# A change to a kernel

A Trainium2 kernel in raw Bass. Each change is traced through the code before it is run; then its result is given, and at the end why.

## The inputs

From the reference program:

~~~python
kernel_name = 'mk_dlrm_tower_d1_rec_r8_282c28'
~~~

The reference program's inputs, by name, type and shape:

~~~text
r_dense_features: float32 [2048, 128]
ids: int32 [2048, 26]
tbl_0: float32 [1250, 128]
tbl_1: float32 [1250, 128]
tbl_2: float32 [125000, 128]
tbl_3: float32 [1000, 128]
tbl_4: float32 [1000, 128]
tbl_5: float32 [1000, 128]
tbl_6: float32 [12500, 128]
tbl_7: float32 [1250, 128]
tbl_8: float32 [1000, 128]
tbl_9: float32 [1250, 128]
tbl_10: float32 [1000, 128]
tbl_11: float32 [1000, 128]
tbl_12: float32 [1250, 128]
tbl_13: float32 [12500, 128]
tbl_14: float32 [1250, 128]
tbl_15: float32 [12500, 128]
tbl_16: float32 [1000, 128]
tbl_17: float32 [1250, 128]
tbl_18: float32 [1000, 128]
tbl_19: float32 [1250, 128]
tbl_20: float32 [12500, 128]
tbl_21: float32 [1000, 128]
tbl_22: float32 [1000, 128]
tbl_23: float32 [12500, 128]
tbl_24: float32 [1250, 128]
tbl_25: float32 [12500, 128]
W_top1: float32 [607, 512]
b_top1: float32 [512]
W_top2: float32 [512, 256]
b_top2: float32 [256]
W_top3: float32 [256, 1]
~~~

## The kernel

This version passes the check below.

~~~python
from contextlib import ExitStack
import numpy as np
import concourse.bass as bass
from concourse import mybir
F32 = mybir.dt.float32
F16 = mybir.dt.float16
BF16 = mybir.dt.bfloat16
I16 = mybir.dt.int16
I32 = mybir.dt.int32
ALU = mybir.AluOpType
ACT = mybir.ActivationFunctionType
B, D, NF = 2048, 128, 27
NE = NF - 1
P = 128
TILES = B // P
SLOTS = 32
NJ = NF - 1
Q, G = 4, P // 4
N1, N2 = 512, 256
VOCAB = [1250, 1250, 125000, 1000, 1000, 1000, 12500, 1250, 1000, 1250, 1000, 1000, 1250, 12500, 1250,
         12500, 1000, 1250, 1000, 1250, 12500, 1000, 1000, 12500, 1250, 12500]
VS = 1000
VC = 8
VPAD = VC * P
NHOT = 8
PER_GROUP = 4
LOOKED = [f for f, v in enumerate(VOCAB) if v == VS][:NHOT]
FETCHED = [f for f in range(NE) if f not in LOOKED]
NFETCH = len(FETCHED)
SLOT_FEATURE = [0] + [f + 1 for f in FETCHED] + [f + 1 for f in LOOKED]
NFIRST = 8
def groups_of(t):
    slots = list(range(1, 1 + NFETCH))
    groups = [slots[a:a + PER_GROUP] for a in range(0, NFETCH, PER_GROUP)]
    if t < 2:
        extra = list(range(1 + NFETCH + NFIRST, NF))
        groups += [extra[a:a + PER_GROUP] for a in range(0, len(extra), PER_GROUP)]
    return groups
GROUPS = [(t, slots) for t in range(TILES) for slots in groups_of(t)]
FIRST = [[t for t, _ in GROUPS].index(t) for t in range(TILES)] + [len(GROUPS)]
PLACES = 13
ROWS_AT = [16 * sum(len(s) for _, s in GROUPS[i % PLACES:i + 1:PLACES]) for i in range(len(GROUPS))]
PER_PAIR = [NFIRST] + [NHOT] * (TILES // 2 - 1)
LOOK_AT = [sum(PER_PAIR[:k]) for k in range(TILES // 2 + 1)]
RING = 4
XT = 4
WIDE = 2 * P
HALVES = 2
ROW = P * NF + SLOTS - NF
BG = G // HALVES
UNITS = 4
UG = G // UNITS
RECTS = []
_at = 0
for _s in range(0, NJ, 3):
    _c = min(3, NJ - _s)
    RECTS.append((_s, _c, min(_s + 3, NJ), _at))
    _at += _c * RECTS[-1][2]
PAIRS = _at
KP = -(-PAIRS // P)
K1, K2 = KP + 1, N1 // P
M1, M2 = N1 // P, N2 // P
LOADS = 5
EARLY = 8
WIDE_PART = 512
DENSE_PARTS = [(j, m) for j in range(EARLY * P // WIDE_PART) for m in range(M1)]
BATCHES = [(t, t + 1) for t in range(0, TILES - 2, 2)] + [(TILES - 2,), (TILES - 1,)]
PARTS = [(0, 1), (2, 3)]
def pair_rows():
    rows = np.full(KP * P, -1, np.int64)
    for s, c, r, off in RECTS:
        for a in range(c):
            for i in range(r):
                j = s + a + 1
                if i < j:
                    x, y = sorted((SLOT_FEATURE[i], SLOT_FEATURE[j]))
                    rows[off + a * r + i] = D + x * NF - x * (x + 1) // 2 + y - x - 1
    return rows
def build(nc, dense_t, ids, ids_hot, tables, hot_tables, w1p, w1a, w1b, b1, w2, b2, w3, out):
    with ExitStack() as ctx:
        def sb(name, shape, dt=F32):
            return ctx.enter_context(nc.sbuf_tensor(name, shape, dt))
        def sem(name):
            return ctx.enter_context(nc.semaphore(name))
        ident = sb("ident", [P, P])
        ids_sb = sb("ids_sb", [P, TILES, NE], I32)
        ids_16 = sb("ids_16", [P, 2, NHOT, WIDE], I16)
        row_of = sb("row_of", [P, VC])
        emb = sb("emb", [P, PLACES, PER_GROUP, D])
        parts = sb("parts", [P, NHOT, 3, VC, D], BF16)
        onehot = sb("onehot", [P, RING, VC, WIDE], BF16)
        xt = sb("xt", [P, XT, ROW])
        stage = emb[:, PLACES - 4:PLACES, :, :].rearrange("p (k c) f d -> p k (c f) d", k=2)
        late = sb("late", [P, NJ * SLOTS + KP * WIDE + M2 * WIDE])
        rest = late[:, 0:2 * VC * D].rearrange("p (k c d) -> p k c d", k=2, c=VC)
        turned = late[:, 0:NJ * SLOTS].rearrange("p (j g) -> p j g", j=NJ)
        pairs_t = late[:, NJ * SLOTS:NJ * SLOTS + KP * WIDE].rearrange("p (c s) -> p c s", c=KP)
        h2 = late[:, NJ * SLOTS + KP * WIDE:].rearrange("p (m s) -> p m s", m=M2)
        dense_sb = sb("dense_sb", [P, B])
        pairs = sb("pairs", [P, 2, KP * P])
        h1 = sb("h1", [P, M1, WIDE])
        y_sb = sb("y_sb", [1, 2, WIDE])
        w1_sb = sb("w1_sb", [P, K1, N1])
        w1b_sb = h1[:, 0:N1 // WIDE, :].rearrange("p m s -> p (m s)")
        dense_1 = sb("dense_1", [P, M1, EARLY * P])
        w2_sb = sb("w2_sb", [P, K2, N2])
        w3_sb = sb("w3_sb", [P, M2])
        b1_sb = sb("b1_sb", [P, M1])
        b2_sb = sb("b2_sb", [P, M2])
        p_fetch = ctx.enter_context(nc.psum_tensor("p_fetch", [P, 2, PER_GROUP, P], F32))
        p_hot = ctx.enter_context(nc.psum_tensor("p_hot", [P, 2, 512], F32))
        pgram = ctx.enter_context(nc.psum_tensor("pgram", [P, HALVES, 512], F32))
        pmix = ctx.enter_context(nc.psum_tensor("pmix", [P, 512], F32))
        ph1 = ctx.enter_context(nc.psum_tensor("ph1", [P, 512], F32))
        ppairs = pmix[:, 0:KP * P].rearrange("p (k s) -> p k s", k=KP)
        s_zero = sem("s_zero")
        s_ident = sem("s_ident")
        s_row_of = sem("s_row_of")
        s_pads = sem("s_pads")
        s_ids = [sem("s_ids_first"), sem("s_ids_rest")]
        s_ids_hot = [sem(f"s_ids_hot{k}") for k in range(2)]
        s_dense = sem("s_dense")
        s_weights = sem("s_weights")
        s_w1ab = sem("s_w1ab")
        s_w1 = sem("s_w1")
        s_part_1 = sem("s_part_1")
        s_dense_1 = sem("s_dense_1")
        s_added = sem("s_added")
        s_stage = [sem(f"s_stage{k}") for k in range(2)]
        s_part = [sem(f"s_part{k}") for k in range(3)]
        s_rest = sem("s_rest")
        s_hot = sem("s_hot")
        s_looked = sem("s_looked")
        s_rows = [sem(f"s_rows{k}") for k in range(PLACES)]
        s_turned = sem("s_turned")
        s_x_fetch = sem("s_x_fetch")
        s_x_hot = sem("s_x_hot")
        s_x_dense = sem("s_x_dense")
        s_gram = sem("s_gram")
        s_flip = sem("s_flip")
        s_pick = [sem("s_pick_dve"), sem("s_pick_act")]
        s_pp = sem("s_pp")
        s_pe = sem("s_pe")
        s_l1 = sem("s_l1")
        s_r1 = sem("s_r1")
        s_l2 = sem("s_l2")
        s_r2 = sem("s_r2")
        s_l3 = sem("s_l3")
        s_y = sem("s_y")
        s_out = [sem("s_out0"), sem("s_out1")]
        block = ctx.enter_context(nc.Block())
        def wait(eng, s, value):
            if value > 0:
                eng.wait_ge(s, value)
        def features(t, first, n):
            rows = xt[:, t % XT, 0:P * NF].rearrange("p (g q f) -> p q g f", q=Q, f=NF)
            return rows[:, :, :, first:first + n]
        def pairs_bank(t):
            return ppairs if t < TILES - 1 else p_fetch[:, len(GROUPS) % 2, 0:KP, :]
        last_ph1 = [p_hot[:, 1, 0:P], p_fetch[:, (len(GROUPS) - 1) % 2, 0, :], p_hot[:, 0, 0:P], ph1[:, 0:P]]
        last_ph2 = [pgram[:, m, 0:P] for m in range(M2)]
        def layer1_bank(b, part):
            return p_hot[:, 0, :] if part == 1 and b == len(BATCHES) - 2 else ph1
        def width(b):
            return P * len(BATCHES[b])
        @block.sync
        def _(sp):
            def load_ids_hot(k):
                if k >= 2:
                    sp.wait_ge(s_hot, LOOK_AT[k - 1])
                sp.dma_start(ids_16[:, k % 2, :, :].rearrange("p n s -> p (n s)"),
                             ids_hot[k:k + 1, :].partition_broadcast(P)).then_inc(s_ids_hot[k % 2], 16)
            def load_table(n):
                if n >= 2:
                    sp.wait_ge(s_rest, n - 1)
                sp.dma_start(stage[:, n % 2, :, :],
                             hot_tables[n].rearrange("(p c) d -> p c d", c=VC)).then_inc(s_stage[n % 2], 16)
            def store(b):
                sp.wait_ge(s_y, b + 1)
                first = P * BATCHES[b][0]
                sp.dma_start(out[first:first + width(b), :].rearrange("s o -> o s"),
                             y_sb[:, b % 2, 0:width(b)]).then_inc(s_out[b % 2], 16)
            sp.dma_start(ids_sb[:, 0, :], ids[:, 0, :]).then_inc(s_ids[0], 16)
            load_table(0)
            load_ids_hot(0)
            load_table(1)
            sp.dma_start(w1_sb[:, KP, :], w1a).then_inc(s_w1ab, 16)
            sp.dma_start(w1b_sb, w1b).then_inc(s_w1ab, 16)
            sp.dma_start(dense_sb[:], dense_t).then_inc(s_dense, 16)
            sp.dma_start(ids_sb[:, 1:TILES, :], ids[:, 1:TILES, :]).then_inc(s_ids[1], 16)
            load_table(2)
            load_table(3)
            load_ids_hot(1)
            for n in range(4, NHOT):
                load_table(n)
            loads = [(w1_sb[:, 0:KP, :], w1p.rearrange("(c p) n -> p c n", p=P)),
                     (w2_sb[:], w2.rearrange("(c p) n -> p c n", p=P)),
                     (w3_sb[:], w3), (b1_sb[:], b1), (b2_sb[:], b2)]
            assert len(loads) == LOADS
            for dst, src in loads:
                sp.dma_start(dst, src).then_inc(s_weights, 16)
            for k in range(2, TILES // 2):
                load_ids_hot(k)
                if k >= 4:
                    store(k - 4)
            for b in range(TILES // 2 - 4, len(BATCHES)):
                store(b)
            for k in range(2):
                sp.wait_ge(s_out[k], 16 * len(BATCHES[k::2]))
        @block.gpsimd
        def _(pool):
            pool.memset(ident[:], 0.0).then_inc(s_zero, 1)
            pool.iota(row_of[:], pattern=[[1, VC]], base=0, channel_multiplier=VC,
                      allow_small_or_imprecise_dtypes=True).then_inc(s_row_of, 1)
            pool.wait_ge(s_zero, 1)
            pool.affine_select(out=ident[:], in_=ident[:], compare_op=ALU.not_equal, fill=1.0, base=0,
                               pattern=[[-1, P]], channel_multiplier=1).then_inc(s_ident, 1)
            def gather(i):
                t, slots = GROUPS[i]
                if i >= PLACES:
                    pool.wait_ge(s_turned, i - PLACES + 1)
                if i == PLACES - 4:
                    pool.wait_ge(s_rest, NHOT)
                for n, slot in enumerate(slots):
                    f = SLOT_FEATURE[slot] - 1
                    pool.indirect_dma_start(
                        out=emb[:, i % PLACES, n, :], out_offset=None, in_=tables[f],
                        in_offset=bass.IndirectOffsetOnAxis(ap=ids_sb[:, t, f:f + 1], axis=0),
                    ).then_inc(s_rows[i % PLACES], 16)
            pool.wait_ge(s_ids[0], 16)
            for i in range(FIRST[1]):
                gather(i)
            pool.wait_ge(s_ids[1], 16)
            for i in range(FIRST[1], len(GROUPS)):
                gather(i)
        @block.tensor
        def _(pe):
            def turn(t, g):
                i = FIRST[t] + g
                pe.wait_ge(s_rows[i % PLACES], ROWS_AT[i])
                wait(pe, s_x_fetch, i - 1)
                for n in range(len(GROUPS[i][1])):
                    last = pe.transpose(p_fetch[:, i % 2, n, :], emb[:, i % PLACES, n, :], ident[:])
                last.then_inc(s_turned, 1)
            def look(k, table, halves=(0, 1)):
                at = LOOK_AT[k] + table
                if 0 in halves:
                    wait(pe, s_x_hot, at - 1)
                    pe.wait_ge(s_hot, at + 1)
                    if k < 2:
                        pe.wait_ge(s_part[2], table + 1)
                products = [(part, v) for part in range(3) for v in range(VC)]
                for half in halves:
                    for part, v in products[12 * half:12 * half + 12]:
                        last = pe.matmul(p_hot[:, at % 2, 0:WIDE], parts[:, table, part, v, :], onehot[:, at % RING, v, :],
                                         start=((part, v) == products[0]), stop=((part, v) == products[-1]))
                if 1 in halves:
                    last.then_inc(s_looked, 1)
            def gram(t, u):
                half = u * HALVES // UNITS
                if u == 0:
                    pe.wait_ge(s_x_fetch, FIRST[t + 1])
                    pe.wait_ge(s_x_hot, LOOK_AT[t // 2 + 1])
                    pe.wait_ge(s_x_dense, t + 1)
                wait(pe, s_flip, HALVES * (t - 1) + half + 1)
                for c in range(u * UG - half * BG, (u + 1) * UG - half * BG):
                    for q in range(Q):
                        first = ((half * BG + c) * Q + q) * NF
                        last = pe.matmul(pgram[SLOTS * q:SLOTS * q + SLOTS, half, c * NJ:c * NJ + NJ],
                                         xt[:, t % XT, first:first + SLOTS], xt[:, t % XT, first + 1:first + NF],
                                         start=True, stop=True)
                last.then_inc(s_gram, 1)
            def turn_pairs(t, b):
                for s in s_pick:
                    pe.wait_ge(s, t + 1)
                wait(pe, s_pe, t)
                if t == 0:
                    pe.wait_ge(s_dense_1, len(DENSE_PARTS))
                if t < TILES - 1:
                    wait(pe, s_y, b)
                else:
                    pe.wait_ge(s_x_fetch, len(GROUPS))
                for c in range(KP):
                    last = pe.transpose(pairs_bank(t)[:, c, :], pairs[:, t % 2, bass.ts(c, P)], ident[:])
                last.then_inc(s_pp, 1)
            def dense_part(i):
                j, m = DENSE_PARTS[i]
                if i == 0:
                    pe.wait_ge(s_dense, 16)
                    pe.wait_ge(s_w1, 1)
                wait(pe, s_dense_1, i - 1)
                pe.matmul((ph1, pmix)[i % 2][:, :], w1_sb[:, KP, bass.ts(m, P)],
                          dense_sb[:, WIDE_PART * j:WIDE_PART * (j + 1)], start=True, stop=True).then_inc(s_part_1, 1)
            def layer1(b, part):
                n = width(b)
                chunks = K1 if BATCHES[b][0] >= EARLY else KP
                pe.wait_ge(s_pe, BATCHES[b][-1] + 1)
                if b < len(BATCHES) - 2 or part == 0:
                    wait(pe, s_r1, 2 * b + part)
                else:
                    pe.wait_ge(s_x_hot, LOOK_AT[-1])
                if (b, part) == (0, 0):
                    pe.wait_ge(s_weights, 16 * LOADS)
                    pe.wait_ge(s_dense_1, len(DENSE_PARTS))
                for at, m in enumerate(PARTS[part]):
                    for c in range(chunks):
                        rhs = pairs_t[:, c, 0:n] if c < KP else dense_sb[:, P * BATCHES[b][0]:P * BATCHES[b][0] + n]
                        last = pe.matmul(layer1_bank(b, part)[:, at * n:at * n + n], w1_sb[:, c, bass.ts(m, P)], rhs,
                                         start=(c == 0), stop=(c == chunks - 1))
                last.then_inc(s_l1, 1)
            def layer2(b):
                n = width(b)
                wait(pe, s_y, b)
                for m in range(M2):
                    for c in range(K2):
                        if m == 0 and c % 2 == 0:
                            pe.wait_ge(s_r1, 2 * b + c // 2 + 1)
                        last = pe.matmul(pmix[:, m * n:m * n + n], w2_sb[:, c, bass.ts(m, P)], h1[:, c, 0:n],
                                         start=(c == 0), stop=(c == K2 - 1))
                last.then_inc(s_l2, 1)
            def layer3(b):
                n = width(b)
                pe.wait_ge(s_r2, b + 1)
                for c in range(M2):
                    last = pe.matmul(pmix[0:1, 0:n], w3_sb[:, c:c + 1], h2[:, c, 0:n], start=(c == 0),
                                     stop=(c == M2 - 1))
                last.then_inc(s_l3, 1)
            def last_layer1_dense():
                pe.wait_ge(s_x_fetch, len(GROUPS))
                pe.wait_ge(s_x_hot, LOOK_AT[-1])
                pe.wait_ge(s_r1, 2 * len(BATCHES) - 2)
                for m in range(M1):
                    pe.matmul(last_ph1[m], w1_sb[:, KP, bass.ts(m, P)], dense_sb[:, B - P:B], start=True, stop=False)
            def last_layers():
                b = len(BATCHES) - 1
                pe.wait_ge(s_pe, TILES)
                for m in range(M1):
                    for c in range(KP):
                        last = pe.matmul(last_ph1[m], w1_sb[:, c, bass.ts(m, P)], pairs_t[:, c, 0:P], start=False,
                                         stop=(c == KP - 1))
                    last.then_inc(s_l1, 1)
                for s in s_pick:
                    pe.wait_ge(s, TILES)
                for m in range(M2):
                    for c in range(K2):
                        if m == 0:
                            pe.wait_ge(s_r1, 2 * b + c + 1)
                        last = pe.matmul(last_ph2[m], w2_sb[:, c, bass.ts(m, P)], h1[:, c, 0:P], start=(c == 0),
                                         stop=(c == K2 - 1))
                    last.then_inc(s_l2, 1)
                pe.wait_ge(s_y, b)
                for c in range(M2):
                    pe.wait_ge(s_r2, b + c + 1)
                    last = pe.matmul(pmix[0:1, 0:P], w3_sb[:, c:c + 1], h2[:, c, 0:P], start=(c == 0), stop=(c == M2 - 1))
                last.then_inc(s_l3, 1)
            pe.wait_ge(s_ident, 1)
            for g in range(FIRST[1]):
                if g < NFIRST:
                    look(0, g)
                turn(0, g)
                dense_part(g)
            for table in range(FIRST[1], NFIRST):
                look(0, table)
                dense_part(table)
            pe.wait_ge(s_pads, 3)
            for t in range(1, TILES - 1):
                k = (t + 1) // 2
                if t % 2 == 1:
                    look(k, 0)
                    turn(t, 0)
                    gram(t - 1, 0)
                    look(k, 1, (0,))
                    gram(t - 1, 1)
                    look(k, 1, (1,))
                    turn(t, 1)
                    gram(t - 1, 2)
                    if t >= 3:
                        layer1((t - 3) // 2, 0)
                    turn(t, 2)
                    gram(t - 1, 3)
                    look(k, 2)
                    turn(t, 3)
                    if t >= 3:
                        layer1((t - 3) // 2, 1)
                    look(k, 3)
                    for g in range(4, FIRST[t + 1] - FIRST[t]):
                        turn(t, g)
                else:
                    look(k, 4)
                    turn(t, 0)
                    gram(t - 1, 0)
                    look(k, 5, (0,))
                    gram(t - 1, 1)
                    look(k, 5, (1,))
                    turn(t, 1)
                    gram(t - 1, 2)
                    if t >= 4:
                        layer2(t // 2 - 2)
                    gram(t - 1, 3)
                    turn(t, 2)
                    if t >= 4:
                        layer3(t // 2 - 2)
                    look(k, 6)
                    turn(t, 3)
                    turn_pairs(t - 2, t // 2 - 1)
                    look(k, 7)
                    turn_pairs(t - 1, t // 2 - 1)
                    turn(t, 4)
            t = TILES - 1
            pair, one, two = len(BATCHES) - 3, len(BATCHES) - 2, len(BATCHES) - 1
            turn(t, 0)
            gram(t - 1, 0)
            gram(t - 1, 1)
            layer1(pair, 0)
            turn(t, 1)
            gram(t - 1, 2)
            gram(t - 1, 3)
            layer1(pair, 1)
            turn(t, 2)
            layer2(pair)
            turn(t, 3)
            layer3(pair)
            turn_pairs(t - 1, one)
            layer1(one, 0)
            layer1(one, 1)
            layer2(one)
            turn(t, 4)
            for u in range(UNITS):
                gram(t, u)
            last_layer1_dense()
            layer3(one)
            turn_pairs(t, two)
            last_layers()
        def pick(eng, copy, t, rects, engine):
            eng.wait_ge(s_flip, HALVES * (t + 1))
            wait(eng, s_pp, t - 1)
            for s, c, r, off in rects:
                last = copy(pairs[:, t % 2, off:off + c * r].rearrange("p (c r) -> p c r", c=c),
                            turned[:, s:s + c, 0:r])
            last.then_inc(s_pick[engine], 1)
        @block.vector
        def _(dve):
            def copy(dst, src):
                return dve.tensor_copy(dst, src)
            def first_rest(n):
                dve.wait_ge(s_part[0], n + 1)
                if n >= 2:
                    dve.wait_ge(s_part[2], n - 1)
                dve.tensor_tensor(rest[:, n % 2, :, :], stage[:, n % 2, :, :],
                                  parts[:, n, 0, :, :], ALU.subtract).then_inc(s_rest, 1)
            def last_part(n):
                dve.wait_ge(s_part[1], n + 1)
                dve.tensor_tensor(parts[:, n, 2, :, :], rest[:, n % 2, :, :],
                                  parts[:, n, 1, :, :], ALU.subtract).then_inc(s_part[2], 1)
            def make_hot(k, table):
                at = LOOK_AT[k] + table
                if table == 0:
                    dve.wait_ge(s_ids_hot[k % 2], 16 * (k // 2 + 1))
                wait(dve, s_looked, at - RING + 1)
                for v in range(VC):
                    last = dve.tensor_scalar(onehot[:, at % RING, v, :], ids_16[:, k % 2, table, :], row_of[:, v:v + 1],
                                             None, ALU.is_equal)
                last.then_inc(s_hot, 1)
            def make_hot_until(at, end):
                for n in range(at, min(end, LOOK_AT[-1])):
                    k = [n < a for a in LOOK_AT].index(True) - 1
                    make_hot(k, n - LOOK_AT[k])
                return max(at, min(end, LOOK_AT[-1]))
            def flip(t):
                dve.wait_ge(s_gram, UNITS * (t + 1))
                for s in s_pick:
                    wait(dve, s, t)
                dve.transpose(turned.rearrange("p j (b c) -> p j b c", b=HALVES),
                              pgram[:, :, 0:BG * NJ].rearrange("p b (c j) -> p j b c", c=BG)).then_inc(s_flip, HALVES)
            def add_dense(b, part):
                dve.wait_ge(s_l1, 2 * b + part + 1)
                both = ph1[:, 0:2 * WIDE].rearrange("p (m s) -> p m s", m=2)
                dve.tensor_tensor(both, both, dense_1[:, PARTS[part][0]:PARTS[part][1] + 1, WIDE * b:WIDE * (b + 1)],
                                  ALU.add).then_inc(s_added, 1)
            def relu2(b):
                n = width(b)
                dve.wait_ge(s_l2, b + 1)
                wait(dve, s_l3, b)
                for m in range(M2):
                    last = dve.tensor_scalar(h2[:, m, 0:n], pmix[:, m * n:m * n + n], b2_sb[:, m:m + 1], 0.0,
                                             ALU.add, ALU.max)
                last.then_inc(s_r2, 1)
            def put_y(b):
                dve.wait_ge(s_l3, b + 1)
                wait(dve, s_out[b % 2], 16 * (b // 2))
                copy(y_sb[:, b % 2, 0:width(b)], pmix[0:1, 0:width(b)]).then_inc(s_y, 1)
            dve.memset(xt[:, :, P * NF:ROW], 0.0).then_inc(s_pads, 1)
            for k in range(2):
                dve.memset(pairs[:, k, PAIRS:KP * P], 0.0).then_inc(s_pads, 1)
            dve.wait_ge(s_row_of, 1)
            first_rest(0)
            last_part(0)
            make_hot(0, 0)
            first_rest(1)
            dve.wait_ge(s_w1ab, 32)
            dve.tensor_tensor(w1_sb[:, KP, :], w1_sb[:, KP, :], w1b_sb, ALU.add).then_inc(s_w1, 1)
            for n in range(1, NHOT):
                if n + 1 < NHOT:
                    first_rest(n + 1)
                last_part(n)
                make_hot_until(n, n + 1)
            made = make_hot_until(NHOT, NFIRST + RING)
            dve.wait_ge(s_part[2], NHOT)
            for t in range(1, TILES):
                made = make_hot_until(made, made + 1)
                made = make_hot_until(made, made + 1)
                if t % 2 == 0 and t >= 4:
                    relu2(t // 2 - 2)
                flip(t - 1)
                pick(dve, copy, t - 1, RECTS[0::2], 0)
                if t % 2 == 0 and t >= 4:
                    put_y(t // 2 - 2)
                early = t % 2 == 1 and 3 <= t < EARLY + 3
                if early:
                    add_dense((t - 3) // 2, 0)
                made = make_hot_until(made, made + 1)
                if early:
                    add_dense((t - 3) // 2, 1)
                made = make_hot_until(made, made + 1)
            t = TILES - 1
            pair, one, two = len(BATCHES) - 3, len(BATCHES) - 2, len(BATCHES) - 1
            relu2(pair)
            put_y(pair)
            relu2(one)
            flip(t)
            pick(dve, copy, t, RECTS[0::2], 0)
            put_y(one)
            dve.wait_ge(s_l3, two)
            for m in range(M2):
                dve.wait_ge(s_l2, two + m + 1)
                dve.tensor_scalar(h2[:, m, 0:P], last_ph2[m], b2_sb[:, m:m + 1], 0.0, ALU.add, ALU.max).then_inc(s_r2, 1)
            put_y(two)
        @block.scalar
        def _(act):
            def copy(dst, src):
                return act.activation(dst, src, ACT.Copy)
            def round_table(n):
                act.wait_ge(s_stage[n % 2], 16 * (n // 2 + 1))
                copy(parts[:, n, 0, :, :], stage[:, n % 2, :, :]).then_inc(s_part[0], 1)
            def round_rest(n):
                act.wait_ge(s_rest, n + 1)
                copy(parts[:, n, 1, :, :], rest[:, n % 2, :, :]).then_inc(s_part[1], 1)
            def free_x(t):
                wait(act, s_gram, UNITS * (t - XT + 1))
            def copy_dense(t):
                if t == 0:
                    act.wait_ge(s_dense, 16)
                free_x(t)
                copy(features(t, 0, 1)[:, :, :, 0], dense_sb[:, bass.ts(t, P)].rearrange("p (q g) -> p q g", q=Q)
                     ).then_inc(s_x_dense, 1)
            def copy_fetch(t, g):
                i = FIRST[t] + g
                act.wait_ge(s_turned, i + 1)
                if g == 0:
                    free_x(t)
                slots = GROUPS[i][1]
                copy(features(t, slots[0], len(slots)),
                     p_fetch[:, i % 2, 0:len(slots), :].rearrange("p f (q g) -> p q g f", q=Q)).then_inc(s_x_fetch, 1)
            def copy_hot(k, table):
                at = LOOK_AT[k] + table
                act.wait_ge(s_looked, at + 1)
                if table == 0:
                    free_x(2 * k + 1)
                t = 2 * k % XT
                rows = xt[:, t:t + 2, 0:P * NF].rearrange("p t (g q f) -> p t q g f", q=Q, f=NF)
                copy(rows[:, :, :, :, 1 + NFETCH + table],
                     p_hot[:, at % 2, 0:WIDE].rearrange("p (t q g) -> p t q g", t=2, q=Q)).then_inc(s_x_hot, 1)
            def copy_pairs(t):
                act.wait_ge(s_pp, t + 1)
                b = [t in tiles for tiles in BATCHES].index(True)
                wait(act, s_l1, 2 * b)
                at = P * (t - BATCHES[b][0])
                copy(pairs_t[:, :, at:at + P], pairs_bank(t)).then_inc(s_pe, 1)
            def copy_dense_part(i):
                j, m = DENSE_PARTS[i]
                act.wait_ge(s_part_1, i + 1)
                copy(dense_1[:, m, WIDE_PART * j:WIDE_PART * (j + 1)], (ph1, pmix)[i % 2][:, :]).then_inc(s_dense_1, 1)
            def relu1(b, part):
                n = width(b)
                if BATCHES[b][0] < EARLY:
                    act.wait_ge(s_added, 2 * b + part + 1)
                else:
                    act.wait_ge(s_l1, 2 * b + part + 1)
                wait(act, s_l2, b)
                for at, m in enumerate(PARTS[part]):
                    last = act.activation(h1[:, m, 0:n], layer1_bank(b, part)[:, at * n:at * n + n], ACT.Relu,
                                          bias=b1_sb[:, m:m + 1])
                last.then_inc(s_r1, 1)
            round_table(0)
            round_rest(0)
            round_table(1)
            for n in range(1, NHOT):
                if n + 1 < NHOT:
                    round_table(n + 1)
                round_rest(n)
                if n == 2:
                    copy_dense(0)
                if n >= 2:
                    if n - 2 < NFIRST:
                        copy_hot(0, n - 2)
                    if n - 2 < FIRST[1]:
                        copy_fetch(0, n - 2)
                    copy_dense_part(n - 2)
            for table in range(NHOT - 2, NFIRST):
                copy_hot(0, table)
                copy_dense_part(table)
            copy_dense(1)
            for t in range(1, TILES - 1):
                k = (t + 1) // 2
                if t % 2 == 1:
                    copy_hot(k, 0)
                    copy_fetch(t, 0)
                    copy_hot(k, 1)
                    copy_fetch(t, 1)
                    copy_dense(t + 1)
                    pick(act, copy, t - 1, RECTS[1::2], 1)
                    copy_fetch(t, 2)
                    if t >= 3:
                        relu1((t - 3) // 2, 0)
                    copy_hot(k, 2)
                    copy_fetch(t, 3)
                    if t >= 3:
                        relu1((t - 3) // 2, 1)
                    copy_hot(k, 3)
                    for g in range(4, FIRST[t + 1] - FIRST[t]):
                        copy_fetch(t, g)
                else:
                    copy_hot(k, 4)
                    copy_fetch(t, 0)
                    copy_hot(k, 5)
                    copy_fetch(t, 1)
                    copy_dense(t + 1)
                    copy_fetch(t, 2)
                    pick(act, copy, t - 1, RECTS[1::2], 1)
                    copy_hot(k, 6)
                    copy_fetch(t, 3)
                    copy_pairs(t - 2)
                    copy_hot(k, 7)
                    copy_pairs(t - 1)
                    copy_fetch(t, 4)
            t = TILES - 1
            pair, one, two = len(BATCHES) - 3, len(BATCHES) - 2, len(BATCHES) - 1
            copy_fetch(t, 0)
            pick(act, copy, t - 1, RECTS[1::2], 1)
            relu1(pair, 0)
            copy_fetch(t, 1)
            relu1(pair, 1)
            copy_fetch(t, 2)
            copy_fetch(t, 3)
            copy_pairs(t - 1)
            relu1(one, 0)
            relu1(one, 1)
            copy_fetch(t, 4)
            pick(act, copy, t, RECTS[1::2], 1)
            copy_pairs(t)
            act.wait_ge(s_l2, two)
            for m in range(M1):
                act.wait_ge(s_l1, 2 * two + m + 1)
                act.activation(h1[:, m, 0:P], last_ph1[m], ACT.Relu, bias=b1_sb[:, m:m + 1]).then_inc(s_r1, 1)
def kernel(**inputs):
    import concourse.bacc as bacc
    from concourse.bass_utils import run_bass_kernel_spmd
    w1 = np.asarray(inputs["W_top1"])
    rows = pair_rows()
    w1p = np.zeros((KP * P, N1), w1.dtype)
    w1p[rows >= 0] = w1[rows[rows >= 0]]
    ids = np.asarray(inputs["ids"])
    arrays = {
        "dense_t": np.asarray(inputs["r_dense_features"]).T,
        "ids": ids.reshape(TILES, P, NE).transpose(1, 0, 2),
        "ids_hot": ids[:, LOOKED].astype(np.int16).reshape(TILES // 2, WIDE, NHOT).transpose(0, 2, 1)
                   .reshape(TILES // 2, NHOT * WIDE),
        **{f"tbl_{f}": inputs[f"tbl_{f}"] for f in FETCHED},
        **{f"tbl_{f}": np.pad(np.asarray(inputs[f"tbl_{f}"]), ((0, VPAD - VS), (0, 0))) for f in LOOKED},
        "w1p": w1p, "w1a": w1[0:D], "w1b": w1[w1.shape[0] - D:],
        "b1": np.asarray(inputs["b_top1"]).reshape(M1, P).T,
        "w2": inputs["W_top2"], "b2": np.asarray(inputs["b_top2"]).reshape(M2, P).T,
        "w3": np.asarray(inputs["W_top3"]).reshape(M2, P).T,
    }
    arrays = {n: np.ascontiguousarray(a) for n, a in arrays.items()}
    nc = bacc.Bacc("TRN2", target_bir_lowering=False, num_devices=1)
    aps = {n: nc.dram_tensor(n, a.shape, mybir.dt.from_np(a.dtype), kind="ExternalInput").ap()
           for n, a in arrays.items()}
    out = nc.dram_tensor("out", (B, 1), F32, kind="ExternalOutput").ap()
    build(nc, aps["dense_t"], aps["ids"], aps["ids_hot"], {f: aps[f"tbl_{f}"] for f in range(NE)},
          [aps[f"tbl_{f}"] for f in LOOKED], aps["w1p"], aps["w1a"], aps["w1b"], aps["b1"], aps["w2"], aps["b2"],
          aps["w3"], out)
    return run_bass_kernel_spmd(nc, [arrays], core_ids=[0]).results[0]["out"]
~~~

## The check

Each version is built for the chip and then run in the instruction-level simulator with its race detector on. The run must end, and the outputs must be finite and agree with the reference within bounds. A version can fail by a data race, a semaphore race, a deadlock, NaN or inf, wrong values, a read of memory that it has not written, or a refusal by the build. The simulator fills memory that was never written with NaN and refuses most reads of bytes that still belong to an earlier tile.

## Change 1, to the kernel above

~~~diff
--- before.py
+++ after.py
@@ -43,6 +43,7 @@
 PER_PAIR = [NFIRST] + [NHOT] * (TILES // 2 - 1)
 LOOK_AT = [sum(PER_PAIR[:k]) for k in range(TILES // 2 + 1)]
 RING = 4
+VH = VC // 2
 XT = 4
 WIDE = 2 * P
 HALVES = 2
@@ -167,7 +168,7 @@
         def _(sp):
             def load_ids_hot(k):
                 if k >= 2:
-                    sp.wait_ge(s_hot, LOOK_AT[k - 1])
+                    sp.wait_ge(s_hot, 2 * LOOK_AT[k - 1])
                 sp.dma_start(ids_16[:, k % 2, :, :].rearrange("p n s -> p (n s)"),
                              ids_hot[k:k + 1, :].partition_broadcast(P)).then_inc(s_ids_hot[k % 2], 16)
             def load_table(n):
@@ -175,6 +176,8 @@
                     sp.wait_ge(s_rest, n - 1)
                 sp.dma_start(stage[:, n % 2, :, :],
                              hot_tables[n].rearrange("(p c) d -> p c d", c=VC)).then_inc(s_stage[n % 2], 16)
+            def load_dense(half):
+                sp.dma_start(dense_sb[:, bass.ts(half, B // 2)], dense_t[:, bass.ts(half, B // 2)]).then_inc(s_dense, 16)
             def store(b):
                 sp.wait_ge(s_y, b + 1)
                 first = P * BATCHES[b][0]
@@ -186,12 +189,15 @@
             load_table(1)
             sp.dma_start(w1_sb[:, KP, :], w1a).then_inc(s_w1ab, 16)
             sp.dma_start(w1b_sb, w1b).then_inc(s_w1ab, 16)
-            sp.dma_start(dense_sb[:], dense_t).then_inc(s_dense, 16)
+            load_table(2)
             sp.dma_start(ids_sb[:, 1:TILES, :], ids[:, 1:TILES, :]).then_inc(s_ids[1], 16)
-            load_table(2)
             load_table(3)
+            load_dense(0)
+            load_table(4)
             load_ids_hot(1)
-            for n in range(4, NHOT):
+            load_table(5)
+            load_dense(1)
+            for n in range(6, NHOT):
                 load_table(n)
             loads = [(w1_sb[:, 0:KP, :], w1p.rearrange("(c p) n -> p c n", p=P)),
                      (w2_sb[:], w2.rearrange("(c p) n -> p c n", p=P)),
@@ -244,18 +250,20 @@
                 last.then_inc(s_turned, 1)
             def look(k, table, halves=(0, 1)):
                 at = LOOK_AT[k] + table
-                if 0 in halves:
-                    wait(pe, s_x_hot, at - 1)
-                    pe.wait_ge(s_hot, at + 1)
-                    if k < 2:
-                        pe.wait_ge(s_part[2], table + 1)
-                products = [(part, v) for part in range(3) for v in range(VC)]
                 for half in halves:
-                    for part, v in products[12 * half:12 * half + 12]:
-                        last = pe.matmul(p_hot[:, at % 2, 0:WIDE], parts[:, table, part, v, :], onehot[:, at % RING, v, :],
-                                         start=((part, v) == products[0]), stop=((part, v) == products[-1]))
-                if 1 in halves:
-                    last.then_inc(s_looked, 1)
+                    if half == 0:
+                        wait(pe, s_x_hot, at - 1)
+                    if k == 0 or half == 0:
+                        pe.wait_ge(s_hot, 2 * at + 1 + half if k == 0 else 2 * at + 2)
+                    for part in range(3):
+                        if k == 0 and half == 0 or k == 1 and half == 0 and part == 2:
+                            pe.wait_ge(s_part[part], table + 1)
+                        for v in range(half * VH, half * VH + VH):
+                            last = pe.matmul(p_hot[:, at % 2, 0:WIDE], parts[:, table, part, v, :], onehot[:, at % RING, v, :],
+                                             start=(half == 0 and part == 0 and v == 0),
+                                             stop=(half == 1 and part == 2 and v == VC - 1))
+                    if half == 1:
+                        last.then_inc(s_looked, 1)
             def gram(t, u):
                 half = u * HALVES // UNITS
                 if u == 0:
@@ -339,6 +347,7 @@
                         last = pe.matmul(last_ph1[m], w1_sb[:, c, bass.ts(m, P)], pairs_t[:, c, 0:P], start=False,
                                          stop=(c == KP - 1))
                     last.then_inc(s_l1, 1)
+                layer3(b - 1)
                 for s in s_pick:
                     pe.wait_ge(s, TILES)
                 for m in range(M2):
@@ -358,10 +367,13 @@
                 if g < NFIRST:
                     look(0, g)
                 turn(0, g)
-                dense_part(g)
+                if g >= 2:
+                    dense_part(g - 2)
             for table in range(FIRST[1], NFIRST):
                 look(0, table)
-                dense_part(table)
+                dense_part(table - 2)
+            for i in range(NFIRST - 2, len(DENSE_PARTS)):
+                dense_part(i)
             pe.wait_ge(s_pads, 3)
             for t in range(1, TILES - 1):
                 k = (t + 1) // 2
@@ -420,16 +432,15 @@
             layer2(pair)
             turn(t, 3)
             layer3(pair)
+            turn(t, 4)
             turn_pairs(t - 1, one)
+            for u in range(UNITS):
+                gram(t, u)
             layer1(one, 0)
             layer1(one, 1)
+            turn_pairs(t, two)
             layer2(one)
-            turn(t, 4)
-            for u in range(UNITS):
-                gram(t, u)
             last_layer1_dense()
-            layer3(one)
-            turn_pairs(t, two)
             last_layers()
         def pick(eng, copy, t, rects, engine):
             eng.wait_ge(s_flip, HALVES * (t + 1))
@@ -452,15 +463,17 @@
                 dve.wait_ge(s_part[1], n + 1)
                 dve.tensor_tensor(parts[:, n, 2, :, :], rest[:, n % 2, :, :],
                                   parts[:, n, 1, :, :], ALU.subtract).then_inc(s_part[2], 1)
-            def make_hot(k, table):
+            def make_hot(k, table, halves=(0, 1)):
                 at = LOOK_AT[k] + table
-                if table == 0:
-                    dve.wait_ge(s_ids_hot[k % 2], 16 * (k // 2 + 1))
-                wait(dve, s_looked, at - RING + 1)
-                for v in range(VC):
-                    last = dve.tensor_scalar(onehot[:, at % RING, v, :], ids_16[:, k % 2, table, :], row_of[:, v:v + 1],
-                                             None, ALU.is_equal)
-                last.then_inc(s_hot, 1)
+                if 0 in halves:
+                    if table == 0:
+                        dve.wait_ge(s_ids_hot[k % 2], 16 * (k // 2 + 1))
+                    wait(dve, s_looked, at - RING + 1)
+                for half in halves:
+                    for v in range(half * VH, half * VH + VH):
+                        last = dve.tensor_scalar(onehot[:, at % RING, v, :], ids_16[:, k % 2, table, :], row_of[:, v:v + 1],
+                                                 None, ALU.is_equal)
+                    last.then_inc(s_hot, 1)
             def make_hot_until(at, end):
                 for n in range(at, min(end, LOOK_AT[-1])):
                     k = [n < a for a in LOOK_AT].index(True) - 1
@@ -493,17 +506,20 @@
             for k in range(2):
                 dve.memset(pairs[:, k, PAIRS:KP * P], 0.0).then_inc(s_pads, 1)
             dve.wait_ge(s_row_of, 1)
-            first_rest(0)
-            last_part(0)
-            make_hot(0, 0)
-            first_rest(1)
+            for n in range(2):
+                first_rest(n)
+                make_hot(0, n, (0,))
+                last_part(n)
+                make_hot(0, n, (1,))
             dve.wait_ge(s_w1ab, 32)
             dve.tensor_tensor(w1_sb[:, KP, :], w1_sb[:, KP, :], w1b_sb, ALU.add).then_inc(s_w1, 1)
-            for n in range(1, NHOT):
+            first_rest(2)
+            for n in range(2, NHOT):
                 if n + 1 < NHOT:
                     first_rest(n + 1)
+                make_hot(0, n, (0,))
                 last_part(n)
-                make_hot_until(n, n + 1)
+                make_hot(0, n, (1,))
             made = make_hot_until(NHOT, NFIRST + RING)
             dve.wait_ge(s_part[2], NHOT)
             for t in range(1, TILES):
@@ -526,9 +542,9 @@
             pair, one, two = len(BATCHES) - 3, len(BATCHES) - 2, len(BATCHES) - 1
             relu2(pair)
             put_y(pair)
-            relu2(one)
             flip(t)
             pick(dve, copy, t, RECTS[0::2], 0)
+            relu2(one)
             put_y(one)
             dve.wait_ge(s_l3, two)
             for m in range(M2):
@@ -548,8 +564,8 @@
             def free_x(t):
                 wait(act, s_gram, UNITS * (t - XT + 1))
             def copy_dense(t):
-                if t == 0:
-                    act.wait_ge(s_dense, 16)
+                if t % (TILES // 2) == 0:
+                    act.wait_ge(s_dense, 16 if t == 0 else 32)
                 free_x(t)
                 copy(features(t, 0, 1)[:, :, :, 0], dense_sb[:, bass.ts(t, P)].rearrange("p (q g) -> p q g", q=Q)
                      ).then_inc(s_x_dense, 1)
@@ -591,24 +607,27 @@
                     last = act.activation(h1[:, m, 0:n], layer1_bank(b, part)[:, at * n:at * n + n], ACT.Relu,
                                           bias=b1_sb[:, m:m + 1])
                 last.then_inc(s_r1, 1)
-            round_table(0)
-            round_rest(0)
-            round_table(1)
-            for n in range(1, NHOT):
+            for n in range(2):
+                round_table(n)
+                round_rest(n)
+            round_table(2)
+            for n in range(2, NHOT):
                 if n + 1 < NHOT:
                     round_table(n + 1)
                 round_rest(n)
                 if n == 2:
                     copy_dense(0)
-                if n >= 2:
-                    if n - 2 < NFIRST:
-                        copy_hot(0, n - 2)
-                    if n - 2 < FIRST[1]:
-                        copy_fetch(0, n - 2)
-                    copy_dense_part(n - 2)
+                g = n - 2
+                copy_hot(0, g)
+                if g < FIRST[1]:
+                    copy_fetch(0, g)
+                if g >= 2:
+                    copy_dense_part(g - 2)
             for table in range(NHOT - 2, NFIRST):
                 copy_hot(0, table)
-                copy_dense_part(table)
+                copy_dense_part(table - 2)
+            for i in range(NFIRST - 2, len(DENSE_PARTS)):
+                copy_dense_part(i)
             copy_dense(1)
             for t in range(1, TILES - 1):
                 k = (t + 1) // 2
@@ -652,11 +671,11 @@
             relu1(pair, 1)
             copy_fetch(t, 2)
             copy_fetch(t, 3)
+            copy_fetch(t, 4)
             copy_pairs(t - 1)
+            pick(act, copy, t, RECTS[1::2], 1)
             relu1(one, 0)
             relu1(one, 1)
-            copy_fetch(t, 4)
-            pick(act, copy, t, RECTS[1::2], 1)
             copy_pairs(t)
             act.wait_ge(s_l2, two)
             for m in range(M1):
~~~

### Trace

**Step 1. Hunks in order.**
- `VH = VC // 2` is 4.
- `load_ids_hot` waits `2 * LOOK_AT[k - 1]` on `s_hot`.
- `load_dense(half)`: two DMAs into halves of `dense_sb`, both incrementing `s_dense` by 16.
- SP order: table 2, ids rest, table 3, dense 0, table 4, ids_hot 1, table 5, dense 1, tables 6 and 7.
- `look`: products ordered by half of the vocabulary chunks. Waits touch `s_hot`, `s_part[0..2]`, `s_x_hot`; bank `p_hot[at % 2]`.
- `last_layers` gains `layer3(b - 1)` (`pmix`, `s_r2`, `s_l3`).
- PE prologue: `dense_part` lags by two (`ph1`, `pmix`, `s_part_1`, `s_dense_1`).
- PE tail: `turn(t, 4)`, `gram(15)`, `turn_pairs(15)` move earlier.
- `make_hot`: two `s_hot` increments per table. The DVE prologue interleaves halves.
- DVE tail: `relu2(one)` goes after `flip(15)` and `pick`.
- `copy_dense`: waits `s_dense` 16 at t=0 and 32 at t=8.
- ACT prologue and tail are reordered to match.

**Step 2. `s_hot` counts.** Table `at` raises `s_hot` to 2at+1, then 2at+2. PE at k=0 waits `2 * at + 1 + half`: 1 and 2 for table 0, 15 and 16 for table 7. For k≥1 the wait is 2at+2 at half 0, and a later `(1,)` call needs no more. Refill k=2 of `ids_16[:, 0]` waits 2·8=16, after both halves of tables 0..7 have read it. Refill k=7 waits 2·48=96, when batch 5 is finished. The counts agree.

**Step 3. `look` accumulation.** Does each chunk appear once with one start? Half 0 takes v 0..3 for parts 0,1,2 and half 1 takes v 4..7. Start is at (0,0,0) and stop at (1,2,7), giving 24 products. At k=0 every part is waited for before use. At k=1 parts 0 and 1 were already awaited on PE at k=0. `wait(pe, s_x_hot, at - 1)` protects the bank. The `onehot` ring is released by `s_looked` at half 1, and `make_hot` waits `at - RING + 1` before half 0. This is sound.

**Step 4. Prologue cycles.** NFETCH is 18, so FIRST[1]=5. DVE does first_rest 0, last_part 0, first_rest 1, last_part 1, then waits `s_w1ab` 32, whose loads are issued with no dependence on later work. ACT does round_table 0, round_rest 0, round_table 1, round_rest 1, round_table 2. `load_table(2)` needs `s_rest` 1, `load_table(3)` needs 2, `load_table(4)` needs 3. first_rest(2) needs `s_part[0]` 3 and `s_part[2]` 1, both reachable. At n=2 ACT rounds table 3, rounds rest 2, then runs copy_dense(0), and `load_dense(0)` is issued by then. PE look(0,2) waits `s_x_hot` 1, from copy_hot(0,0). DVE make_hot(0,4) waits `s_looked` 1. No cycle appears.

**Step 5. Dense parts.** PE issues parts 0,1,2 at g=2,3,4, parts 3,4,5 at tables 5,6,7, then 6 and 7. ACT copies 0..3 at g=2..5, 4 and 5 at tables 6 and 7, then 6 and 7. Part 5 waits `s_dense_1` 4, which ACT reaches at g=5. Parts read columns 0..1023, exactly half 0. Coverage is right.

**Step 6. `s_dense`: what meets the value 16?** Two DMAs each add 16. The waits at 16 are in PE, `if i == 0: pe.wait_ge(s_dense, 16)`, and in ACT, `act.wait_ge(s_dense, 16 if t == 0 else 32)`. Is DMA 0 known to have landed before DMA 1 is issued? SP issues load_dense(1) after load_table(5), whose wait is `s_rest` ≥ 4, met by first_rest(3). first_rest(3) needs `s_part[0]` 4, from ACT round_table(3), and `s_part[2]` 2, from last_part(1). ACT runs round_table(3) before `copy_dense(0)`. DVE reaches first_rest(3) ahead of any make_hot that needs `s_looked`. PE's dense_part(0) is not upstream either. SP itself never waits on `s_dense`. load_table(4) and load_table(5) sit on other semaphores, and nothing they await depends on dense 0 having landed.

So both dense DMAs can be in flight together. The Trainium skill's DMA page states that completion is not FIFO per issuing engine, and that two in-flight DMAs sharing one semaphore let a wait for the first be met by increments of the second. The SP queue therefore closes nothing. The wait at 16 may pass with half 0 partly absent, and dense_part(0) and copy_dense(0) would then read unready bytes. The wait at 32 is a full total and is sound. This finding stands.

**Step 7. Other shared DMA semaphores.** Tables n and n+2 share `s_stage`, but load n+2 waits `s_rest` n+1, after round_table(n) consumed the first count. `s_w1ab` and `s_weights` are awaited only at totals. `s_ids` has separate entries for first and rest. Only `s_dense` has an intermediate wait with overlapping loads.

**Step 8. Dense second half.** copy_dense(8) waits 32. PE's gram(8) waits `s_x_dense` 9 before layer1(4) reads columns from 1024. That read is ordered.

**Step 9. Tail.** Batches: pair=6, one=7, two=8. turn(15,4) is i=79 and waits `s_x_fetch` 78, from copy_fetch(15,2). turn_pairs(14) waits `s_y` 7, from put_y(6), which precedes flip(15) on DVE. gram(15) waits `s_x_fetch` 80; ACT does copy_fetch(15,4) before copy_pairs(14). It also waits `s_flip` 29 and 30, from flip(14). turn_pairs(15) waits picks at 16, and neither pick depends on layer1(7). It writes `p_fetch[:, 0]` after `s_x_fetch` 80. copy_pairs(15) waits `s_l1` 16, so `pairs_t` is free. No cycle and no overwrite.

**Step 10. Late `layer3(one)`.** layer2(7) writes `pmix` after `s_pe` 15 and `s_y` 7. relu2(7) reads it, and layer3(7) waits `s_r2` 8. The open groups from last_layer1_dense lie in `p_hot`, `p_fetch[:, 1]` and `ph1`, so a start in `pmix` does not clear their bits. `h2` is rewritten only after `s_l3` 8. The final layer3 waits `s_y` 8, after put_y(7). `last_ph2` reuses `pgram` after picks at 16, hence after flip(15). All ordered.

**Step 11. Weighing.** Everything but step 6 closes. The `s_dense` wait at 16 can be met by increments of two unordered DMAs, which a detector should report even if half 0 lands first in simulated time. A data race on `dense_sb` is the secondary reading of the same fault. The forecast is a semaphore race; a pass remains possible only if the detector treats one queue's completions as ordered.

Verdict before the run: it fails with a semaphore race (chance of passing: 17 in 100).

### Result

The version failed with a semaphore race.

~~~text
SemaphoreRace: SP (I-69) increments semaphore 108:s_dense from 16 to 32 and is not ordered after Activation (I-6675)'s wait for it >= 16, which can be met by SP (I-63) (incremented it to 16) and also by this update: on hardware the wait may pass after either.
~~~

## Trying a fix

Step 6 found this: I-63 and I-69 are the DMAs of `load_dense(0)` and `load_dense(1)`, and the Activation wait at 16 is in `copy_dense(0)`. The same slip sits in `dense_part(0)`. Each half needs its own semaphore, which keeps both loads free to overlap.

~~~diff
--- before.py
+++ after.py
@@ -121,5 +121,5 @@
         s_ids = [sem("s_ids_first"), sem("s_ids_rest")]
         s_ids_hot = [sem(f"s_ids_hot{k}") for k in range(2)]
-        s_dense = sem("s_dense")
+        s_dense = [sem(f"s_dense{k}") for k in range(2)]
         s_weights = sem("s_weights")
         s_w1ab = sem("s_w1ab")
@@ -178,5 +178,6 @@
                              hot_tables[n].rearrange("(p c) d -> p c d", c=VC)).then_inc(s_stage[n % 2], 16)
             def load_dense(half):
-                sp.dma_start(dense_sb[:, bass.ts(half, B // 2)], dense_t[:, bass.ts(half, B // 2)]).then_inc(s_dense, 16)
+                sp.dma_start(dense_sb[:, bass.ts(half, B // 2)],
+                             dense_t[:, bass.ts(half, B // 2)]).then_inc(s_dense[half], 16)
             def store(b):
                 sp.wait_ge(s_y, b + 1)
@@ -295,5 +296,5 @@
                 j, m = DENSE_PARTS[i]
                 if i == 0:
-                    pe.wait_ge(s_dense, 16)
+                    pe.wait_ge(s_dense[0], 16)
                     pe.wait_ge(s_w1, 1)
                 wait(pe, s_dense_1, i - 1)
@@ -566,5 +567,5 @@
             def copy_dense(t):
                 if t % (TILES // 2) == 0:
-                    act.wait_ge(s_dense, 16 if t == 0 else 32)
+                    act.wait_ge(s_dense[t // (TILES // 2)], 16)
                 free_x(t)
                 copy(features(t, 0, 1)[:, :, :, 0], dense_sb[:, bass.ts(t, P)].rearrange("p (q g) -> p q g", q=Q)
~~~

Each dense semaphore now gets one increment of 16, and every wait asks for that full total, so no other load can meet it. `copy_dense(8)` waits for half 1, and `layer1(4)` stays behind it through `s_x_dense`. One more semaphore is small against the 256 on the core, of which some are reserved. The remaining risk is a second fault in the reordered prologue or tail that this one hid; steps 4, 5, 9 and 10 hold on a recount. Chance of passing: 90 in 100.

The patched version passed the check.

The run confirms that the reported race is gone and that no second fault showed; the patched version was not run on a chip. The patch cures the fault: each wait counts one load in full. The two dense loads may still overlap, and no part of the change is given up. The run did not test the `dense_part` and `copy_dense` hunks apart. No other line of the printed code waits on or raises `s_dense`.

## Why change 1 failed

The deciding rule is in the message ("can be met by ... also by this update") and in the Trainium skill's page on DMA: when two DMAs in flight share a semaphore, increments of the second can meet the first one's wait before its data has landed. By that page a chip could read stale `dense_sb` bytes in `copy_dense(0)` and `dense_part(0)`. Before the change, one load and its full count of 16 protected both.

The trace in hindsight. Step 6 decided it: it looked for an order between the second dense load and the first one's completion or the waits for 16, found none, and refused to use queue order. The message does not name the PE wait, which has the same form. Step 7's screening of the other DMA semaphores holds on recount. The patched version keeps the other edits, so the check found no fault in the reordering of steps 2 to 5 and 8 to 10; on a chip that was not run.

To carry over. When two DMAs share a semaphore, as after the split of one load, and a wait asks for the first count alone, check that the second increment is ordered after that wait or after the first DMA's completion; either is enough. Order of issue on one queue gives neither.
